# A change to a kernel

A Trainium2 kernel in raw Bass. Each change is traced through the code before it is run; then its result is given, and at the end why.

## The inputs

From the reference program:

~~~python
kernel_name = 'mk_recurrent_d1_jaxref_r4_507147'
_drawn_inputs = setup_inputs
def setup_inputs(seed: int=0):
    np.random.seed(seed)
    _w = jnp.asarray
    def _L0_attn_setup():
        import jax, jax.numpy as jnp
        import numpy as np
        import math
        NUM_RFS = 256
        DIM = 256
        OUT_DIM = 256
        B, S = (4, 512)
        def _rfs(xw, ab, AB, gs):
            dot_products = jnp.einsum('...d,rd->...r', xw, ab[:, None] * gs)
            correction = (0.5 * jnp.sum(xw * xw, axis=-1))[..., None] * (ab * ab)
            return 1.0 / math.sqrt(NUM_RFS) * AB * jnp.exp(dot_products - correction)
        key = jax.random.key(seed)
        k1, k2, k3, k4 = jax.random.split(key, 4)
        x = jax.random.normal(k1, (B, S, DIM), dtype=jnp.float32) * 0.03
        input_weights = jax.random.normal(k2, (OUT_DIM, DIM), dtype=jnp.float32) * 0.03
        xis = jax.random.uniform(k3, (NUM_RFS,), dtype=jnp.float32) * 0.5
        proj_matrix = jax.random.normal(k4, (NUM_RFS, DIM), dtype=jnp.float32)
        return {'x': x, 'input_weights': input_weights, 'xis': xis, 'proj_matrix': proj_matrix}
    _L0_attn_in = _L0_attn_setup()
    def _L0_ffn_setup():
        import jax, jax.numpy as jnp
        import numpy as np
        D_IN, D_HID = (256, 1024)
        def _ternary(key, shape):
            return jax.random.randint(key, shape, -1, 2).astype(jnp.float32)
        def _tlin(x, w, s):
            return jnp.einsum('bsi,oi->bso', x, w) * s
        key = jax.random.key(seed)
        ks = jax.random.split(key, 12)
        inv = lambda fan: 1.0 / np.sqrt(fan).astype(np.float32)
        return {'x': jax.random.normal(ks[0], (4, 512, D_IN), dtype=jnp.float32), 'w1_w': _ternary(ks[1], (D_HID, D_IN)), 'w1_s': jax.random.uniform(ks[2], (D_HID,), dtype=jnp.float32) * inv(D_IN), 'w2_w': _ternary(ks[3], (D_HID, D_IN)), 'w2_s': jax.random.uniform(ks[4], (D_HID,), dtype=jnp.float32) * inv(D_IN), 'h1_w': _ternary(ks[5], (D_HID, D_HID)), 'h1_s': jax.random.uniform(ks[6], (D_HID,), dtype=jnp.float32) * inv(D_HID), 'h2_w': _ternary(ks[7], (D_HID, D_HID)), 'h2_s': jax.random.uniform(ks[8], (D_HID,), dtype=jnp.float32) * inv(D_HID), 'w3_w': _ternary(ks[9], (D_IN, D_HID)), 'w3_s': jax.random.uniform(ks[10], (D_IN,), dtype=jnp.float32) * inv(D_HID)}
    _L0_ffn_in = _L0_ffn_setup()
    _d = {'L0_attn_x': _L0_attn_in['x'], 'L0_attn_input_weights': _L0_attn_in['input_weights'], 'L0_attn_xis': _L0_attn_in['xis'], 'L0_attn_proj_matrix': _L0_attn_in['proj_matrix'], 'L0_ffn_w1_w': _L0_ffn_in['w1_w'], 'L0_ffn_w1_s': _L0_ffn_in['w1_s'], 'L0_ffn_w2_w': _L0_ffn_in['w2_w'], 'L0_ffn_w2_s': _L0_ffn_in['w2_s'], 'L0_ffn_h1_w': _L0_ffn_in['h1_w'], 'L0_ffn_h1_s': _L0_ffn_in['h1_s'], 'L0_ffn_h2_w': _L0_ffn_in['h2_w'], 'L0_ffn_h2_s': _L0_ffn_in['h2_s'], 'L0_ffn_w3_w': _L0_ffn_in['w3_w'], 'L0_ffn_w3_s': _L0_ffn_in['w3_s']}
    _x0 = _d['L0_attn_x']
    _d['L0_attn_x'] = jax.random.normal(jax.random.fold_in(jax.random.key(seed), 1), (8, 1024, 256), dtype=_x0.dtype)
    del _x0
    return _d
def setup_inputs(seed=0):
    import zlib
    import numpy as np
    out = dict(_drawn_inputs(seed))
    spreads = {}
    factors = {}
    for name, (base, spread) in spreads.items():
        noise = np.random.default_rng([zlib.crc32(name.encode()), seed]).standard_normal(out[name].shape)
        drawn = base * np.exp(spread * noise) if base else spread * noise
        out[name] = jnp.asarray(drawn.astype(out[name].dtype))
    for name, factor in factors.items():
        out[name] = (out[name] * factor).astype(out[name].dtype)
    return out
~~~

## The kernel

This version passes the check below. Lines that stand in the diff are not repeated here, as marked.

~~~python
from contextlib import ExitStack
import concourse.bass as bass
from concourse import mybir
P = 128
D = 256
H = 1024
R = 256
T = 512
NB = T // P
KD = D // P
KH = H // P
RSQRT_SEED = float(0x5F3759DF)
ALU = mybir.AluOpType
ACT = mybir.ActivationFunctionType
F32 = mybir.dt.float32
F32R = mybir.dt.float32r
I32 = mybir.dt.int32
FF, DOT, H1, H2, USES = 0, 8, 10, 18, 26
NSTAGE = 3
PAIRS = [(2, 3), (6, 7), (0, 1)]
BANK_DOT = (6, 7)
BANK_XT = (6, 7)
# ... lines 23 to 29 stand in the diff
    out = [("w1", k) for k in range(KD)] + [("w2", k) for k in range(KD)]
    out += [("h1", k) for k in range(KH)] + [("h2", k) for k in range(KH)]
    out += [("w3", k) for k in range(0, KH, 4)]
    return out
def build(nc, x, win, proj, cols_in, w3s_in, wT, out):
    NT = x.shape[0] // T
    chunks = layer_chunks()
    n_of = {name: sum(c[0] == name for c in chunks) for name in ("w1", "w2", "h1", "h2", "w3")}
    cover = [n_of["w1"] + n_of["w2"], n_of["h1"], n_of["h2"] + n_of["w3"]]
    upto = [cover[0], cover[0] + cover[1], sum(cover)]
    with ExitStack() as ctx:
        def sb(name, shape, dt=F32):
            return ctx.enter_context(nc.sbuf_tensor(name, shape, dt))
        def sem(name):
            return ctx.enter_context(nc.semaphore(name))
        W = {
            "w1": sb("w1", [P, KD, H], F32R), "w2": sb("w2", [P, KD, H], F32R),
            "h1": sb("h1", [P, KH, H], F32R), "h2": sb("h2", [P, KH, H], F32R),
# ... lines 48 to 67 stand in the diff
        ones = sb("ones", [P, 1])
        ck = sb("ck", [P, 32])
        ckr = sb("ckr", [P, 3])
        flags = sb("flags", [1, 3], I32)
        st = sb("st", [P, NB, 6])
# ... lines 73 to 79 stand in the diff
        s_wi = sem("s_wi")
        s_x = sem("s_x")
# ... lines 82 to 110 stand in the diff
        lay = ("ff", "h1", "h2", "w3")
        g_raw = {n: [sem(f"g_raw_{n}{i}") for i in range(2)] for n in lay}
        g_lo = {n: sem("g_lo_" + n) for n in lay}
        p_us = {n: sem("p_us_" + n) for n in lay}
# ... lines 115 to 128 stand in the diff
        block = ctx.enter_context(nc.Block())
        def chunk_dst(i):
            name, k = chunks[i]
            if name == "w3":
                return W[name][:, k:k + 4, :].rearrange("p a b -> p (a b)")
# ... lines 134 to 156 stand in the diff
            def store(t):
                for j in range(2):
                    sp.wait_ge(v_o, 2 * t + j + 1)
                    sp.dma_start(o_t[t][:, 2 * j:2 * j + 2, :], res[:, 2 * j:2 * j + 2, :]).then_inc(s_out, 16)
            for t in range(NT):
                if t:
                    store(t - 1)
                    sp.wait_ge(s_out, 32 * t)
                sp.dma_start(res[:, :, :], x_t[t]).then_inc(s_res, 16)
                if t + 2 < NT:
                    load_x(t + 2)
            store(NT - 1)
            sp.wait_ge(s_out, 32 * NT)
        @block.gpsimd
# ... lines 171 to 180 stand in the diff
                n0 = t * len(pieces)
                def fetch(c):
                    if n0 + c >= 2:
                        pool.wait_ge(g_lo[name], n0 + c - 1)
                    src = pieces[c][0]
                    slot = piece[:, c % 2, :].rearrange("p (a b) -> p a b", a=src.shape[1])
                    pool.dma_start(slot, src).then_inc(g_raw[name][c % 2], 16)
                fetch(0)
                for c, (_, rounded) in enumerate(pieces):
                    if c + 1 < len(pieces):
                        fetch(c + 1)
                    pool.wait_ge(g_raw[name][c % 2], 16 * ((n0 + c) // 2 + 1))
                    if n0 + c >= 2:
                        pool.wait_ge(p_us[name], n0 + c - 1)
                    a = rounded.shape[1]
                    slot = piece[:, c % 2, :].rearrange("p (a b) -> p a b", a=a)
                    dst = lo[:, c % 2, :].rearrange("p (a b) -> p a b", a=a)
                    pool.tensor_tensor(dst, slot, rounded.bitcast(F32), ALU.subtract).then_inc(g_lo[name], 1)
            def pieces_of(name, m):
                blk = slice(m * P, (m + 1) * P)
                return [(w_kpm[name][:, k:k + 2, blk], W[name][:, k:k + 2, blk])
                        for k in range(0, w_kpm[name].shape[1], 2)]
            pieces = {n: [q for m in range(KH) for q in pieces_of(n, m)] for n in ("h1", "h2")}
            pieces["ff"] = [q for m in range(KH) for n in ("w1", "w2") for q in pieces_of(n, m)]
            pieces["w3"] = [(w_kpm["w3"][:, k:k + 1, :], W["w3"][:, k:k + 1, :])
                            for b in range(NB) for k in range(KH)]
            def load_flag(n):
                pool.wait_ge(v_fl, n + 1)
                return pool.value_load(flags[0:1, n:n + 1])
            rounds = {}
            for t in range(NT + 1):
                if t == 0:
                    rounds[0] = load_flag(0)
                if t < NT:
                    with pool.If(rounds[0] > 0):
                        if t:
                            pool.wait_ge(p_st, USES * t)
                        stream("ff", t, pieces["ff"])
                if t:
                    with pool.If(rounds[2] > 0):
                        pool.wait_ge(p_st, USES * t + (DOT if t < NT else 0))
                        stream("w3", t - 1, pieces["w3"])
                if t == NT:
                    break
                if t == 0:
                    rounds[1] = load_flag(1)
                with pool.If(rounds[1] > 0):
                    pool.wait_ge(p_st, USES * t + H1)
                    stream("h1", t, pieces["h1"])
                if t == 0:
                    rounds[2] = load_flag(2)
                with pool.If(rounds[2] > 0):
                    pool.wait_ge(p_st, USES * t + H2)
                    stream("h2", t, pieces["h2"])
        @block.tensor
        def _(pe):
            def transposes(dst, src, blk):
# ... lines 238 to 247 stand in the diff
            def flag_sum(n):
                pe.wait_ge(v_ckr, n + 1)
# ... lines 250 to 272 stand in the diff
                for name, c, piece_terms in more:
                    pe.wait_ge(g_lo[name], c + 1)
                    for stat, mov in piece_terms:
                        mm = pe.matmul(dst, stat, mov, start=False, stop=False)
                    mm.then_inc(p_us[name], 1)
                return pe.matmul(dst, *terms[-1], start=False, stop=True)
            def gated(t, general):
                for m in range(KH):
                    i = USES * t + FF + m
                    if m == 0 and t:
                        pe.wait_ge(a_st, USES * (t - 1) + H2 + 6)
                    elif m == 2:
# ... lines 285 to 291 stand in the diff
                    for n, name in enumerate(("w1", "w2")):
                        c = 2 * m + n
                        terms = [(W[name][:, k, blk], xT[:, k, xh, :]) for k in range(KD) for xh in range(2)]
                        more = [("ff", 2 * KH * t + c, [(lo[:, c % 2, k * P:(k + 1) * P], xT[:, k, xh, :])
                                                         for k in range(KD) for xh in range(2)])] if general else []
                        last = group(ps[:, PAIRS[m % 3][n], :], terms, more)
                    last.then_inc(p_st, 1)
            def hidden(t, layer, general):
                name, base = (("h1", H1), ("h2", H2))[layer]
                act = buf(t, layer)
                for m in range(KH):
                    i = USES * t + base + m
                    if m >= 4 or layer == 1:
                        pe.wait_ge(a_st, i - 3)
                    elif m == 0:
                        pe.wait_ge(v_b, KH * t + 7)
                    elif m >= 2 and t:
                        pe.wait_ge(v_y, 2 * (t - 1) + m - 1)
                    blk = slice(m * P, (m + 1) * P)
                    terms = [(W[name][:, k, blk], act[:, k, h, :]) for k in range(KH) for h in range(2)]
                    more = []
                    if general:
                        for kc in range(KH // 2):
                            more.append((name, 4 * KH * t + 4 * m + kc,
                                         [(lo[:, kc % 2, q * P:(q + 1) * P], act[:, 2 * kc + q, h, :])
                                          for q in range(2) for h in range(2)]))
                    if m == 0:
                        before = USES * t + (FF if layer == 0 else H1)
                        pe.wait_ge(v_st, before + KH)
                    group(ps[:, hidden_bank(m), :], terms, more).then_inc(p_st, 1)
            def down(t, general):
                act = buf(t, 2)
                for b in range(NB):
                    if b == 0:
                        pe.wait_ge(v_st, USES * (t + 1))
                        if t + 1 < NT:
                            pe.wait_ge(v_b, KH * (t + 1) + 6)
                    tok = slice(b * P, (b + 1) * P)
                    terms = [(act[:, k, h, tok], W["w3"][:, k, :]) for k in range(KH) for h in range(2)]
                    more = [("w3", NB * KH * t + KH * b + k, [(act[:, k, h, tok], lo[:, k % 2, :]) for h in range(2)])
                            for k in range(KH)] if general else []
                    last = group(ps[:, BANK_Y[b // 2], (b % 2) * D:(b % 2 + 1) * D], terms, more)
                    if b % 2:
                        last.then_inc(p_y, 1)
            def mix(t):
                for b in range(NB):
# ... lines 338 to 349 stand in the diff
                    if b % 2:
                        last.then_inc(p_s, 1)
            def either(flag, layer):
                with pe.If(flag > 0):
# ... lines 354 to 379 stand in the diff
                if t:
# ... lines 381 to 386 stand in the diff
                if t == 0:
                    flag_sum(1)
                    rounds[1] = load_flag(1)
                either(rounds[1], lambda general: hidden(t, 0, general))
                if t == 0:
                    flag_sum(2)
                if t + 1 < NT:
                    turn_x(t + 1)
                mix(t)
# ... lines 396 to 422 stand in the diff
                        if t == 0:
                            take(TAKE[FF][m])
                        to_stage(USES * t + FF + m, PAIRS[m % 3][0], ACT.Silu, scale_col(0, m))
                if t:
                    for j in range(2):
                        act.wait_ge(v_y, 2 * (t - 1) + j + 1)
# ... lines 429 to 441 stand in the diff
            def link(ins):
                chained[0] += 1
                ins.then_inc(v_c, 1)
                dve.wait_ge(v_c, chained[0])
            at = iter(range(len(chunks)))
# ... lines 447 to 453 stand in the diff
                        n = upto.index(i + 1)
                        dve.wait_ge(v_ck, i + 1)
                        dve.reduce_sum(ckr[:, n:n + 1], ck[:, upto[n] - cover[n]:upto[n]],
                                       mybir.AxisListType.X).then_inc(v_ckr, 1)
                        waiting.append(n)
            waiting = []
            def give_flag():
                n = waiting.pop()
                dve.wait_ge(p_fl, n + 1)
                dve.tensor_copy(flags[0:1, n:n + 1], ps[0:1, BANK_FLAG, n:n + 1]).then_inc(v_fl, 1)
            def split(hi, rest, full):
# ... lines 465 to 477 stand in the diff
                link(dve.bn_stats(st[:, b, :], xin[:, b, :]))
                return dve.bn_aggr(mv[:, b, :], st[:, b, :])
            def rstd():
                var, y, u = sm[:, 0, :], sm[:, 1, :], sm[:, 2, :]
# ... lines 482 to 500 stand in the diff
                    if n == 3:
# ... lines 502 to 552 stand in the diff
                        i = USES * t + FF + m
                        if t == 0:
                            take(TAKE[FF][m])
                        full = stage[:, i % NSTAGE, :]
                        dve.wait_ge(a_st, i + 1)
                        dve.scalar_tensor_tensor(out=full, in0=ps[:, PAIRS[m % 3][1], :], scalar=scale_col(1, m),
                                                 in1=full, op0=ALU.mult, op1=ALU.mult).then_inc(v_b, 1)
                        dve.wait_ge(v_b, KH * t + m + 1)
                        h = buf(t, 0)
                        split(h[:, m, 0, :], h[:, m, 1, :], full).then_inc(v_st, 1)
                if t:
                    for j in range(2):
                        dve.wait_ge(p_y, 2 * (t - 1) + j + 1)
                        for b in range(2):
# ... lines 567 to 581 stand in the diff
                    split(F[:, r, 0, :], F[:, r, 1, :], stage[:, i % NSTAGE, :]).then_inc(v_st, 1)
                if t == 0:
                    give_flag()
                for layer, base in ((0, H1), (1, H2)):
                    for m in range(KH):
# ... lines 587 to 592 stand in the diff
                        if layer == 0 and m < 7 and t + 1 < NT:
                            part(t + 1, m)
                    if layer == 0:
                        if t == 0:
                            give_flag()
                        if t + 1 < NT:
                            turned(t + 1)
def kernel(**inputs):
    import numpy as np
    import concourse.bacc as bacc
    from concourse.bass_utils import run_bass_kernel_spmd as run
    a = {k.removeprefix("L0_"): np.asarray(v) for k, v in inputs.items()}
    x = a["attn_x"]
    def by_partition(v):
        return v.reshape(-1, P).T
    arrays = {
        "in_x": x.reshape(-1, D),
        "in_win": a["attn_input_weights"],
        "in_proj": a["attn_proj_matrix"],
        "in_cols": np.concatenate([by_partition(a[n]) for n in
                                   ("ffn_w1_s", "ffn_w2_s", "ffn_h1_s", "ffn_h2_s", "attn_xis")], axis=1),
        "in_w3s": np.broadcast_to(a["ffn_w3_s"], (P, D)),
    }
    for n in ("w1", "w2", "h1", "h2", "w3"):
        arrays["in_" + n] = a[f"ffn_{n}_w"].T
    arrays = {k: np.ascontiguousarray(v) for k, v in arrays.items()}
    nc = bacc.Bacc("TRN2", target_bir_lowering=False, num_devices=1)
    t = {k: nc.dram_tensor(k, v.shape, mybir.dt.from_np(v.dtype), kind="ExternalInput").ap()
         for k, v in arrays.items()}
    out = nc.dram_tensor("out_0", arrays["in_x"].shape, F32, kind="ExternalOutput").ap()
    build(nc, t["in_x"], t["in_win"], t["in_proj"], t["in_cols"], t["in_w3s"],
          {n: t["in_" + n] for n in ("w1", "w2", "h1", "h2", "w3")}, out)
    r = run(nc, [arrays], core_ids=[0])
    return r.results[0]["out_0"].reshape(x.shape)
~~~

## The check

Each version is built for the chip and then run in the instruction-level simulator with its race detector on. The run must end, and the outputs must be finite and agree with the reference within bounds. A version can fail by a data race, a semaphore race, a deadlock, NaN or inf, wrong values, a read of memory that it has not written, or a refusal by the build. The simulator fills memory that was never written with NaN and refuses most reads of bytes that still belong to an earlier tile.

## Change 1, to the kernel above

~~~diff
--- before.py
+++ after.py
@@ -23,7 +23,11 @@
 BANK_Y = (0, 1)
 BANK_S = (4, 5)
 BANK_Q = 5
-BANK_FLAG = 4
+BANK_FLAG = 5
+BANK_PT = 1
+BANK_WT = 0
+BANK_QW = 4
+BANK_DW = 4
 def hidden_bank(m):
     return (m + 2) % 4
 def layer_chunks():
@@ -48,20 +52,21 @@
             "w3": sb("w3", [P, KH, D], F32R),
         }
         PT = sb("PT", [P, 2, KD, R], F32R)
-        C4 = sb("C4", [P, R], F32R)
         WS = sb("WS", [P, 2, KD, D], F32R)
-        A = [sb("bufA", [P, KH, 2, T], F32R), sb("bufB", [P, KH, 2, T], F32R)]
+        with nc.sbuf_tensor("land", [P, KH, 1024], F32) as land:
+            pass
+        bufB = sb("bufB", [P, KH, 2, T], F32R)
+        A = [sb("bufA", [P, KH, 2, T], F32R), bufB]
         xT = sb("xT", [P, KD, 2, T], F32R)
         F = sb("F", [P, KD, 2, T], F32R)
-        qrow = sb("qrow", [P, T], F32R)
+        qrow = sb("qrow", [P, T])
         stage = sb("stage", [P, NSTAGE, T])
         xin = sb("xin", [P, NB, D])
         res = sb("res", [P, NB, D])
         yt = sb("yt", [P, 2, T])
-        raw = sb("raw", [P, 1024])
         piece = sb("piece", [P, 2, 256])
         lo = sb("lo", [P, 2, 256], F32R)
-        Q4 = sb("Q4", [P, 4 * (NB - 1) + P])
+        QB = sb("QB", [P, NB, P])
         cols = sb("cols", [P, 34])
         w3s = sb("w3s", [P, D])
         ident = sb("ident", [P, P])
@@ -73,7 +78,9 @@
         mv = sb("mv", [P, NB, 2])
         sm = sb("sm", [P, 4, NB])
         ss = sb("ss", [P, NB])
-        small = sb("small", [P, 8])
+        ssw = sb("ssw", [P, KD])
+        ab2 = sb("ab2", [P, KD])
+        amp = sb("amp", [P, 3, KD])
         ps = ctx.enter_context(nc.psum_tensor("ps", [P, 8, T], F32))
         s_par = sem("s_par")
         s_pj = sem("s_pj")
@@ -82,29 +89,37 @@
         s_res = sem("s_res")
         s_out = sem("s_out")
         g_cst = sem("g_cst")
-        p_tp = sem("p_tp")
+        p_pw = sem("p_pw")
+        p_qw = sem("p_qw")
         p_fl = sem("p_fl")
         p_dw = sem("p_dw")
         p_xT = sem("p_xT")
+        p_q = sem("p_q")
         p_st = sem("p_st")
         p_y = sem("p_y")
         p_s = sem("p_s")
         a_ck = sem("a_ck")
         a_ab = sem("a_ab")
+        a_pj = sem("a_pj")
+        a_sqw = sem("a_sqw")
+        a_sq = sem("a_sq")
         a_ew = sem("a_ew")
         a_st = sem("a_st")
         a_y = sem("a_y")
         v_c = sem("v_c")
         v_ck = sem("v_ck")
-        v_pj = sem("v_pj")
-        v_q4 = sem("v_q4")
+        v_qw = sem("v_qw")
         v_pt = sem("v_pt")
+        v_dw = sem("v_dw")
         v_wt = sem("v_wt")
         v_ckr = sem("v_ckr")
         v_fl = sem("v_fl")
         v_xn = sem("v_xn")
+        v_qb = sem("v_qb")
+        v_qr = sem("v_qr")
         v_xT = sem("v_xT")
         v_b = sem("v_b")
+        v_e = sem("v_e")
         v_st = sem("v_st")
         v_y = sem("v_y")
         v_o = sem("v_o")
@@ -115,14 +130,23 @@
         def scale_col(layer, m):
             return cols[:, 8 * layer + m:8 * layer + m + 1]
         xis = cols[:, 32:34]
-        q4 = Q4[:, 0:4 * NB].rearrange("p (b c) -> p b c", c=4)
         def buf(t, layer):
             return A[(3 * t + layer) % 2]
-        slots = [raw[:, :], res[:, :, :].rearrange("p a b -> p (a b)"), yt[:, :, :].rearrange("p a b -> p (a b)")]
-        NS = len(slots)
+        NS = KH + 2
+        flat = [v[:, :, :].rearrange("p a b -> p (a b)") for v in (res, yt)]
+        slots = [land[:, k, :] for k in range(KH)] + flat
         s_ck = [sem(f"s_ck{i}") for i in range(NS)]
-        pj = slots[1].rearrange("p (a b) -> p a b", a=4)[:, 0:2, :]
-        wi = slots[2].rearrange("p (a b) -> p a b", a=4)[:, 0:2, :]
+        slot_of = [0, 1, 2, 3, 4, 5, 6, 7, 0, 1, 2, 3, 4, 5, 6, 7, 8, 9, 4, 5, 6, 7]
+        assert len(slot_of) == len(chunks)
+        def landed(i):
+            return s_ck[slot_of[i]], 16 * slot_of[:i + 1].count(slot_of[i])
+        def in_slot_before(i):
+            return max((j for j in range(i) if slot_of[j] == slot_of[i]), default=None)
+        pj = slots[8].rearrange("p (a b) -> p a b", a=4)[:, 0:2, :]
+        wi = slots[9].rearrange("p (a b) -> p a b", a=4)[:, 0:2, :]
+        QBw = slots[9][:, 2 * D:3 * D].rearrange("p (a b) -> p a b", a=2)
+        qw = slots[9][:, 3 * D:4 * D]
+        WF = wi
         w_kpm = {n: w.rearrange("(k p) m -> p k m", p=P) for n, w in wT.items()}
         x_t = x.rearrange("(t p b) d -> t p b d", p=P, b=NB)
         o_t = out.rearrange("(t p b) d -> t p b d", p=P, b=NB)
@@ -134,23 +158,26 @@
             return W[name][:, k, :]
         @block.sync
         def _(sp):
+            sp.dma_start(xin[:, :, :], x_t[0]).then_inc(s_x, 16)
             sp.dma_start(cols[:, :], cols_in).then_inc(s_par, 16)
             sp.dma_start(pj[:, :, :], proj.rearrange("(a p) d -> p a d", p=P)).then_inc(s_pj, 16)
             sp.dma_start(wi[:, :, :], win.rearrange("(a p) d -> p a d", p=P)).then_inc(s_wi, 16)
-            sp.dma_start(xin[:, :, :], x_t[0]).then_inc(s_x, 16)
-            sp.dma_start(w3s[:, :], w3s_in).then_inc(s_par, 16)
             def load_x(t):
                 sp.wait_ge(p_xT, t)
+                sp.wait_ge(a_sq, NB * t)
                 sp.dma_start(xin[:, :, :], x_t[t]).then_inc(s_x, 16)
             for i, (name, k) in enumerate(chunks):
-                if i == 1:
-                    sp.wait_ge(p_tp, 2)
-                    sp.wait_ge(v_q4, 1)
-                if i >= NS:
-                    sp.wait_ge(v_ck, i - NS + 1)
+                if slot_of[i] == 8:
+                    sp.wait_ge(p_pw, 2)
+                    sp.wait_ge(a_sqw, 2)
+                    sp.wait_ge(v_dw, 2)
+                if in_slot_before(i) is not None:
+                    sp.wait_ge(v_ck, in_slot_before(i) + 1)
                 n = 4 if name == "w3" else 1
-                sp.dma_start(slots[i % NS].rearrange("p (a b) -> p a b", a=n),
-                             w_kpm[name][:, k:k + n, :]).then_inc(s_ck[i % NS], 16)
+                sp.dma_start(slots[slot_of[i]].rearrange("p (a b) -> p a b", a=n),
+                             w_kpm[name][:, k:k + n, :]).then_inc(landed(i)[0], 16)
+                if i + 1 == upto[0]:
+                    sp.dma_start(w3s[:, :], w3s_in).then_inc(s_par, 16)
                 if i + 1 == upto[1] and NT > 1:
                     load_x(1)
             sp.wait_ge(v_ck, len(chunks))
@@ -171,10 +198,7 @@
         def _(pool):
             pool.memset(ident[:, :], 0.0).then_inc(g_cst, 1)
             pool.memset(ones[:, :], 1.0).then_inc(g_cst, 1)
-            pool.memset(Q4[:, :], 0.0).then_inc(g_cst, 1)
-            pool.memset(C4[:, :].bitcast(F32), 0.0).then_inc(g_cst, 1)
-            pool.memset(qrow[:, :].bitcast(F32), 0.0).then_inc(g_cst, 1)
-            pool.wait_ge(g_cst, 5)
+            pool.wait_ge(g_cst, 2)
             pool.affine_select(out=ident[:, :], in_=ident[:, :], compare_op=ALU.not_equal, fill=1.0,
                                base=0, pattern=[[-1, P]], channel_multiplier=1).then_inc(g_cst, 1)
             def stream(name, t, pieces):
@@ -238,10 +262,6 @@
                 for b in range(src.shape[1]):
                     last = pe.transpose(dst[:, b * P:(b + 1) * P], src[:, b, blk * P:(blk + 1) * P], ident[:, :])
                 return last
-            def norm_rows():
-                for b in range(NB):
-                    last = pe.transpose(ps[:, BANK_Q, b * P:(b + 1) * P], Q4[:, 4 * b:4 * b + P], ident[:, :])
-                return last
             def load_flag(n):
                 pe.wait_ge(v_fl, n + 1)
                 return pe.value_load(flags[0:1, n:n + 1])
@@ -250,23 +270,20 @@
                 pe.matmul(ps[0:1, BANK_FLAG, n:n + 1], ckr[:, n:n + 1], ones[:, :],
                           start=True, stop=True).then_inc(p_fl, 1)
             def dot(dst, r, src, n):
-                first = True
-                for kd in range(KD):
-                    for wh in range(2):
-                        for xh in range(2):
-                            pe.matmul(dst, PT[:, wh, kd, r * P:(r + 1) * P], src[:, kd, xh, 0:n],
-                                      start=first, stop=False)
-                            first = False
-                return pe.matmul(dst, C4[:, r * P:(r + 1) * P], qrow[:, 0:n], start=False, stop=True)
+                return group(dst, [(PT[:, wh, kd, r * P:(r + 1) * P], src[:, kd, xh, 0:n])
+                                   for kd in range(KD) for wh in range(2) for xh in range(2)])
             def turn_x(t):
                 pe.wait_ge(v_xn, t + 1)
                 if t:
-                    pe.wait_ge(v_o, 2 * (t - 1))
                     pe.wait_ge(a_st, USES * (t - 1) + DOT + 2)
-                norm_rows()
                 for kd in range(KD):
                     last = transposes(ps[:, BANK_XT[kd], :], xin, kd)
                 last.then_inc(p_xT, 1)
+                pe.wait_ge(v_qb, t + 1)
+                if t:
+                    pe.wait_ge(v_o, 2 * (t - 1))
+                    pe.wait_ge(v_fl, 3)
+                transposes(ps[:, BANK_Q, :], QB, 0).then_inc(p_q, 1)
             def group(dst, terms, more=()):
                 for n, (stat, mov) in enumerate(terms[:-1]):
                     pe.matmul(dst, stat, mov, start=(n == 0), stop=False)
@@ -285,7 +302,7 @@
                         if t:
                             pe.wait_ge(a_st, USES * t)
                         else:
-                            pe.wait_ge(a_ew, 2)
+                            pe.wait_ge(v_pt, 2)
                     elif m >= 3:
                         pe.wait_ge(v_b, KH * t + m - 2)
                     blk = slice(m * P, (m + 1) * P)
@@ -338,12 +355,11 @@
                     if b == 0:
                         pe.wait_ge(v_st, USES * t + DOT + 2)
                         if t == 0:
-                            pe.wait_ge(v_fl, 3)
                             pe.wait_ge(v_wt, 2)
                         else:
                             pe.wait_ge(v_o, 2 * t)
                     if b == 2 and t + 1 < NT:
-                        pe.wait_ge(v_xT, 3 * (t + 1) + 1)
+                        pe.wait_ge(v_qr, t + 2)
                     tok = slice(b * P, (b + 1) * P)
                     terms = [(F[:, r, h, tok], WS[:, g, r, :]) for r in range(KD) for h in range(2) for g in range(2)]
                     last = group(ps[:, BANK_S[b // 2], (b % 2) * D:(b % 2 + 1) * D], terms)
@@ -354,26 +370,24 @@
                     layer(True)
                 with pe.Else():
                     layer(False)
-            pe.wait_ge(g_cst, 6)
-            pe.wait_ge(v_pj, 2)
+            pe.wait_ge(g_cst, 3)
+            pe.wait_ge(a_pj, 2)
             for kd in range(KD):
-                last = transposes(ps[:, 6, kd * R:(kd + 1) * R], pj, kd)
-            last.then_inc(p_tp, 1)
+                last = transposes(ps[:, BANK_PT, kd * R:(kd + 1) * R], pj, kd)
+            last.then_inc(p_pw, 1)
             pe.wait_ge(s_wi, 16)
             for kd in range(KD):
-                last = transposes(ps[:, 7, kd * D:(kd + 1) * D], wi, kd)
-            last.then_inc(p_tp, 1)
-            pe.wait_ge(v_q4, 1)
-            norm_rows().then_inc(p_tp, 1)
-            pe.wait_ge(v_pt, 3)
-            for r in range(KD):
-                dot(ps[:, r, 0:D], r, F, D).then_inc(p_dw, 1)
+                last = transposes(ps[:, BANK_WT, kd * D:(kd + 1) * D], wi, kd)
+            last.then_inc(p_pw, 1)
+            pe.wait_ge(v_qw, 1)
+            transposes(ps[:, BANK_QW, 0:D], QBw, 0).then_inc(p_qw, 1)
             turn_x(0)
             rounds = {}
             for t in range(NT + 1):
                 if t < NT:
-                    pe.wait_ge(v_xT, 3 * (t + 1))
+                    pe.wait_ge(v_xT, 2 * (t + 1))
                     if t == 0:
+                        pe.wait_ge(v_qr, 1)
                         flag_sum(0)
                         rounds[0] = load_flag(0)
                     either(rounds[0], lambda general: gated(t, general))
@@ -381,6 +395,9 @@
                     either(rounds[2], lambda general: down(t - 1, general))
                 if t == NT:
                     break
+                if t == 0:
+                    for r in range(KD):
+                        dot(ps[:, BANK_DW, r * D:(r + 1) * D], r, F, D).then_inc(p_dw, 1)
                 pe.wait_ge(v_b, KH * (t + 1))
                 for r in range(KD):
                     dot(ps[:, BANK_DOT[r], :], r, xT, T).then_inc(p_st, 1)
@@ -396,27 +413,41 @@
                 if t == 0:
                     rounds[2] = load_flag(2)
                 either(rounds[2], lambda general: hidden(t, 1, general))
-        TAKE = {"start": [cover[0]], FF: [1] * KH, H1: [1, 1, 2, 1, 1, 2, 1, 1]}
+        TAKE = {"start": [cover[0]], FF: [1] * KH, H1: [2, 2, 2, 1, 1, 1, 1, 0]}
         assert sum(TAKE[FF]) == cover[1] and sum(TAKE[H1]) == cover[2]
         @block.scalar
         def _(act):
             at = iter(range(len(chunks)))
             def take(n):
                 for i in [next(at) for _ in range(n)]:
-                    act.wait_ge(s_ck[i % NS], 16 * (i // NS + 1))
-                    act.activation(chunk_dst(i), slots[i % NS], ACT.Identity).then_inc(a_ck, 1)
+                    act.wait_ge(*landed(i))
+                    act.activation(chunk_dst(i), slots[slot_of[i]], ACT.Identity).then_inc(a_ck, 1)
             def to_stage(i, bank, func, scale=1.0):
                 act.wait_ge(p_st, i + 1)
                 if i >= NSTAGE:
                     act.wait_ge(v_st, i - NSTAGE + 1)
                 act.activation(stage[:, i % NSTAGE, :], ps[:, bank, :], func, scale=scale).then_inc(a_st, 1)
-            act.wait_ge(s_par, 32)
-            act.activation(small[:, 2:4], xis, ACT.Exp).then_inc(a_ab, 1)
-            for r in range(KD):
-                act.wait_ge(p_dw, r + 1)
-                act.activation(stage[:, 1 + r, 0:D], ps[:, r, 0:D], ACT.Exp).then_inc(a_ew, 1)
+            def squares(dst, src, signal, before):
+                if before:
+                    act.wait_ge(signal, before)
+                act.activation(ps[:, BANK_Q, 0:D], src, ACT.Square, accum_out=dst).then_inc(signal, 1)
+            def norms(t):
+                act.wait_ge(v_xn, t + 1)
+                if t:
+                    act.wait_ge(v_qb, t)
+                    act.wait_ge(v_o, 2 * (t - 1))
+                for b in range(NB):
+                    squares(ss[:, b:b + 1], xin[:, b, :], a_sq, NB * t + b)
+            act.wait_ge(s_par, 16)
+            act.activation(amp[:, 0, :], xis, ACT.Exp).then_inc(a_ab, 1)
+            act.wait_ge(s_pj, 16)
+            for a in range(KD):
+                act.activation(pj[:, a, :], pj[:, a, :], ACT.Copy, scale=xis[:, a:a + 1]).then_inc(a_pj, 1)
+            act.wait_ge(s_wi, 16)
+            for a in range(KD):
+                squares(ssw[:, a:a + 1], wi[:, a, :], a_sqw, a)
+            norms(0)
             take(TAKE["start"][0])
-            act.wait_ge(v_wt, 2)
             for t in range(NT + 1):
                 if t < NT:
                     for m in range(KH):
@@ -429,13 +460,22 @@
                         act.activation(yt[:, j, :], yt[:, j, :], ACT.Silu).then_inc(a_y, 1)
                 if t == NT:
                     break
+                if t == 0:
+                    for r in range(KD):
+                        act.wait_ge(v_dw, r + 1)
+                        act.activation(WF[:, r, :], WF[:, r, :], ACT.Exp).then_inc(a_ew, 1)
                 for r in range(KD):
-                    to_stage(USES * t + DOT + r, BANK_DOT[r], ACT.Exp)
+                    i = USES * t + DOT + r
+                    act.wait_ge(v_e, KD * t + r + 1)
+                    full = stage[:, i % NSTAGE, :]
+                    act.activation(full, full, ACT.Exp).then_inc(a_st, 1)
                 for layer, base in ((0, H1), (1, H2)):
                     for m in range(KH):
                         if t == 0 and layer == 0:
                             take(TAKE[H1][m])
                         to_stage(USES * t + base + m, hidden_bank(m), ACT.Gelu, scale_col(2 + layer, m))
+                        if layer == 0 and m == 5 and t + 1 < NT:
+                            norms(t + 1)
         @block.vector
         def _(dve):
             chained = [0]
@@ -447,7 +487,8 @@
             def take(n):
                 for i in [next(at) for _ in range(n)]:
                     dve.wait_ge(a_ck, i + 1)
-                    dve.scalar_tensor_tensor(out=slots[i % NS], in0=slots[i % NS], scalar=1.0,
+                    slot = slots[slot_of[i]]
+                    dve.scalar_tensor_tensor(out=slot, in0=slot, scalar=1.0,
                                              in1=chunk_dst(i).bitcast(F32), op0=ALU.mult, op1=ALU.not_equal,
                                              accum_out=ck[:, i:i + 1]).then_inc(v_ck, 1)
                     if i + 1 in upto:
@@ -465,13 +506,12 @@
                 link(dve.tensor_copy(hi, full))
                 return dve.tensor_tensor(rest, full, hi.bitcast(F32), ALU.subtract)
             def norm_cols(dst, sums):
-                link(dve.tensor_scalar(dst[:, :, 0].bitcast(F32R), sums, 0.5, None, ALU.mult))
-                dve.tensor_copy(dst[:, :, 1], dst[:, :, 0])
-                link(dve.scalar_tensor_tensor(out=dst[:, :, 2], in0=sums, scalar=0.5, in1=dst[:, :, 0],
-                                              op0=ALU.mult, op1=ALU.subtract))
-                return dve.tensor_copy(dst[:, :, 3], dst[:, :, 2])
-            def squares(dst, src):
-                link(dve.tensor_tensor_reduce(ps[:, BANK_Q, 0:D], src, src, 1.0, 0.0, ALU.mult, ALU.add, dst))
+                for b in range(dst.shape[1]):
+                    last = dve.tensor_scalar(dst[:, b, :], sums[:, b:b + 1].to_broadcast([P, P]), -0.5, None, ALU.mult)
+                return last
+            def exponent(out, prods, r, norm):
+                return dve.scalar_tensor_tensor(out=out, in0=norm, scalar=ab2[:, r:r + 1], in1=prods,
+                                                op0=ALU.mult, op1=ALU.add)
             def stats(t, b):
                 if b == 0:
                     dve.wait_ge(s_x, 16 * (t + 1))
@@ -482,19 +522,13 @@
                 link(dve.tensor_scalar(var, mv[:, :, 1], 1e-5, None, ALU.add))
                 link(dve.tensor_scalar(y.bitcast(I32), var.bitcast(I32), 1, None, ALU.logical_shift_right))
                 link(dve.tensor_scalar(y.bitcast(I32), y.bitcast(I32), -1.0, RSQRT_SEED, ALU.mult, ALU.add))
-                for _ in range(4):
+                for _ in range(3):
                     link(dve.scalar_tensor_tensor(out=u, in0=y, scalar=-0.5, in1=y, op0=ALU.mult, op1=ALU.mult))
                     link(dve.tensor_tensor(u, u, var, ALU.mult))
                     link(dve.scalar_tensor_tensor(out=y, in0=u, scalar=1.5, in1=y, op0=ALU.add, op1=ALU.mult))
             def normalise(t, b):
                 return dve.tensor_scalar(xin[:, b, :], xin[:, b, :], mv[:, b, 0:1], sm[:, 1, b:b + 1],
                                          ALU.subtract, ALU.mult)
-            def norms(t):
-                for b in range(NB):
-                    squares(ss[:, b:b + 1], xin[:, b, :])
-                if t:
-                    dve.wait_ge(p_xT, t)
-                norm_cols(q4, ss[:, :]).then_inc(v_xn, 1)
             def part(t, n):
                 if n < 4:
                     last = stats(t, n)
@@ -502,51 +536,49 @@
                         link(last)
                 elif n == 4:
                     rstd()
-                elif n == 5:
                     for b in range(NB):
                         last = normalise(t, b)
-                    link(last)
+                    last.then_inc(v_xn, 1)
                 elif n == 6:
-                    norms(t)
+                    dve.wait_ge(a_sq, NB * (t + 1))
+                    if t:
+                        dve.wait_ge(p_q, t)
+                    norm_cols(QB, ss).then_inc(v_qb, 1)
             def turned(t):
                 dve.wait_ge(p_xT, t + 1)
-                dve.tensor_copy(qrow[0:4, :], ps[0:4, BANK_Q, :]).then_inc(v_xT, 1)
                 for kd in range(KD):
                     split(xT[:, kd, 0, :], xT[:, kd, 1, :], ps[:, BANK_XT[kd], :]).then_inc(v_xT, 1)
-            dve.wait_ge(s_par, 32)
-            dve.wait_ge(s_pj, 16)
-            for a in range(KD):
-                dve.tensor_scalar(pj[:, a, :], pj[:, a, :], xis[:, a:a + 1], None, ALU.mult).then_inc(v_pj, 1)
-            dve.wait_ge(g_cst, 5)
-            nab2 = small[:, 0:2]
-            link(dve.scalar_tensor_tensor(out=nab2, in0=xis, scalar=-1.0, in1=xis, op0=ALU.mult, op1=ALU.mult))
-            link(dve.tensor_copy(q4[:, 0:2, 0].bitcast(F32R), nab2))
-            link(dve.tensor_tensor(q4[:, 0:2, 1], nab2, q4[:, 0:2, 0], ALU.subtract))
-            dve.tensor_copy(q4[:, 0:2, 2:4], q4[:, 0:2, 0:2])
-            dve.wait_ge(s_wi, 16)
-            for a in range(KD):
-                squares(ss[:, a:a + 1], wi[:, a, :])
-            norm_cols(q4[:, 2:4, :], ss[:, 0:2]).then_inc(v_q4, 1)
-            dve.wait_ge(p_tp, 1)
-            split(PT[:, 0, :, :], PT[:, 1, :, :], ps[:, 6, :].rearrange("p (a b) -> p a b", a=KD)).then_inc(v_pt, 1)
-            dve.wait_ge(p_tp, 2)
-            split(F[:, :, 0, 0:D], F[:, :, 1, 0:D], ps[:, 7, :].rearrange("p (a b) -> p a b", a=KD)).then_inc(v_pt, 1)
-            dve.wait_ge(p_tp, 3)
-            dve.tensor_copy(C4[0:4, :], ps[0:4, BANK_Q, 0:R])
-            dve.tensor_copy(qrow[0:4, 0:D], ps[0:4, BANK_Q, R:R + D]).then_inc(v_pt, 1)
-            for n in range(7):
+                    if kd == 0 and t:
+                        norm_row(t)
+            def norm_row(t):
+                dve.wait_ge(p_q, t + 1)
+                dve.tensor_copy(qrow[:, :], ps[:, BANK_Q, :]).then_inc(v_qr, 1)
+            def final(t):
+                dve.wait_ge(s_res, 16 * (t + 1))
+                for j in range(2):
+                    dve.wait_ge(a_y, 2 * t + j + 1)
+                    dve.wait_ge(p_s, 2 * t + j + 1)
+                    link(dve.tensor_tensor(yt[:, j, :], yt[:, j, :], ps[:, BANK_S[j], :], ALU.mult))
+                    o = res[:, 2 * j:2 * j + 2, :].rearrange("p a b -> p (a b)")
+                    dve.tensor_tensor(o, o, yt[:, j, :], ALU.add).then_inc(v_o, 1)
+            for n in range(5):
                 part(0, n)
-            dve.wait_ge(a_ab, 1)
-            link(dve.tensor_scalar(small[:, 4:6], small[:, 2:4], 1.0 / 16.0, None, ALU.mult))
-            link(dve.tensor_tensor(small[:, 6:8], small[:, 4:6], small[:, 4:6], ALU.mult))
-            for r in range(KD):
-                dve.wait_ge(a_ew, r + 1)
-                w = stage[:, 1 + r, 0:D]
-                link(dve.tensor_scalar(w, w, small[:, 6 + r:7 + r], None, ALU.mult))
-                split(WS[:, 0, r, :], WS[:, 1, r, :], w).then_inc(v_wt, 1)
+            dve.wait_ge(a_sqw, 2)
+            norm_cols(QBw, ssw).then_inc(v_qw, 1)
+            part(0, 6)
             turned(0)
+            norm_row(0)
             take(TAKE["start"][0])
+            dve.wait_ge(p_pw, 2)
+            split(F[:, :, 0, 0:D], F[:, :, 1, 0:D],
+                  ps[:, BANK_WT, :].rearrange("p (a b) -> p a b", a=KD)).then_inc(v_pt, 1)
+            split(PT[:, 0, :, :], PT[:, 1, :, :],
+                  ps[:, BANK_PT, :].rearrange("p (a b) -> p a b", a=KD)).then_inc(v_pt, 1)
             give_flag()
+            dve.wait_ge(p_qw, 1)
+            dve.wait_ge(s_par, 16)
+            dve.tensor_tensor(ab2[:, :], xis, xis, ALU.mult)
+            link(dve.tensor_copy(qw, ps[:, BANK_QW, 0:D]))
             for t in range(NT + 1):
                 if t < NT:
                     for m in range(KH):
@@ -567,15 +599,29 @@
                             half = slice(b * D, (b + 1) * D)
                             last = dve.tensor_tensor(yt[:, j, half], ps[:, BANK_Y[j], half], w3s[:, :], ALU.mult)
                         last.then_inc(v_y, 1)
-                    dve.wait_ge(s_res, 16 * t)
-                    for j in range(2):
-                        dve.wait_ge(a_y, 2 * (t - 1) + j + 1)
-                        dve.wait_ge(p_s, 2 * (t - 1) + j + 1)
-                        link(dve.tensor_tensor(yt[:, j, :], yt[:, j, :], ps[:, BANK_S[j], :], ALU.mult))
-                        o = res[:, 2 * j:2 * j + 2, :].rearrange("p a b -> p (a b)")
-                        dve.tensor_tensor(o, o, yt[:, j, :], ALU.add).then_inc(v_o, 1)
                 if t == NT:
+                    final(t - 1)
                     break
+                if t == 0:
+                    for r in range(KD):
+                        dve.wait_ge(p_dw, r + 1)
+                        exponent(WF[:, r, :], ps[:, BANK_DW, r * D:(r + 1) * D], r, qw).then_inc(v_dw, 1)
+                    dve.wait_ge(a_ab, 1)
+                    link(dve.tensor_scalar(amp[:, 1, :], amp[:, 0, :], 1.0 / 16.0, None, ALU.mult))
+                    link(dve.tensor_tensor(amp[:, 2, :], amp[:, 1, :], amp[:, 1, :], ALU.mult))
+                for r in range(KD):
+                    i = USES * t + DOT + r
+                    dve.wait_ge(p_st, i + 1)
+                    dve.wait_ge(v_st, i - NSTAGE + 1)
+                    exponent(stage[:, i % NSTAGE, :], ps[:, BANK_DOT[r], :], r, qrow[:, :]).then_inc(v_e, 1)
+                if t:
+                    final(t - 1)
+                if t == 0:
+                    for r in range(KD):
+                        dve.wait_ge(a_ew, r + 1)
+                        w = WF[:, r, :]
+                        link(dve.tensor_scalar(w, w, amp[:, 2, r:r + 1], None, ALU.mult))
+                        split(WS[:, 0, r, :], WS[:, 1, r, :], w).then_inc(v_wt, 1)
                 for r in range(KD):
                     i = USES * t + DOT + r
                     dve.wait_ge(a_st, i + 1)
@@ -587,6 +633,7 @@
                         i = USES * t + base + m
                         if t == 0 and layer == 0:
                             take(TAKE[H1][m])
+                            dve.wait_ge(v_ck, cover[0] + cover[1] + sum(TAKE[H1][:m + 1]))
                         dve.wait_ge(a_st, i + 1)
                         h = buf(t, 1 + layer)
                         split(h[:, m, 0, :], h[:, m, 1, :], stage[:, i % NSTAGE, :]).then_inc(v_st, 1)
~~~

### Trace

1. The diff, hunk by hunk.
- Bank names: `BANK_FLAG` moves to 5. `BANK_PT` 1, `BANK_WT` 0, `BANK_QW` 4 and `BANK_DW` 4 are new.
- Buffers: `C4`, `raw`, `Q4` and `small` go. `land` is allocated and freed before `bufB`. `QB`, `ssw`, `ab2` and `amp` arrive, and `qrow` becomes F32.
- Semaphores: `p_pw`, `p_qw`, `p_q`, `a_pj`, `a_sqw`, `a_sq`, `v_qw`, `v_dw`, `v_qb`, `v_qr`, `v_e` arrive. `p_tp`, `v_pj`, `v_q4` go.
- Slots: ten now, eight in `land`, slot 8 is `res`, slot 9 is `yt`. `pj` is in slot 8; `wi`, `WF`, `QBw` and `qw` are in slot 9.
- Sync queue: new load order and new gates.
- Pool: fewer memsets.
- Tensor: `norm_rows` gone, `dot` without `C4`, set-up dot moved after `gated(0)` and `down`.
- Scalar: squares, projection scaling and in-place exponentials.
- Vector: `exponent`, `norm_row`, `final`, a three-pass `rstd`, and a `v_ck` wait in the H1 loop.

2. Space. Out go 1 KiB (`C4`), 4 KiB (`raw`) and 560 B (`Q4`). In come 2 KiB (`QB`) and some tens of bytes. `land` is 8*1024*4 = 32 KiB and `bufB` is 8*2*512*4 = 32 KiB. If the freed bytes are reused, slot k is exactly `bufB[:, k]`. The sum shrinks.

3. Does a write of `bufB` hit a chunk still in `land`? At t=0 `buf(0, 1)` is `A[1]` = `bufB`, first written in H1. `TAKE[H1] = [2, 2, 2, 1, 1, 1, 1, 0]` takes chunks 12 to 21. Slot 0's last chunk is 8, taken in FF. Slots 4, 5, 6, 7 end with chunks 18, 19, 20, 21, taken at m = 3, 4, 5, 6, each one trip before the write at m = 4, 5, 6, 7. The line `dve.wait_ge(v_ck, cover[0] + cover[1] + sum(TAKE[H1][:m + 1]))` makes those Vector reads complete, and the Scalar reads came before through `a_ck`.

4. Counts. Chunks are 4 + 8 + 8 + 2 = 22 and `slot_of` has 22 entries. Index 16 is slot 8, index 17 is slot 9, and 18 to 21 are slots 4 to 7. `landed(18)` gives 16*3, after chunks 4 and 12. The DMA for 18 waits `v_ck` 13, so no two DMAs are in flight on one semaphore.

5. Who still uses slot 8 when chunk 16 lands? `pj` is read by the first transposes, and `p_pw` 2 covers them. `res` gets no other write until `s_ck`'s chunks are taken, since the sync queue waits `v_ck` 22 before it loads tiles into `res`.

6. Who still uses slot 9 when chunk 17 lands? The queue's gates are `if slot_of[i] == 8:` with `p_pw` 2, `a_sqw` 2 and `v_dw` 2, then `if in_slot_before(i) is not None:`. For i = 17 the slot is 9, so the first does not apply, and `in_slot_before(17)` is None, so neither does the second. Chunk 17 is issued right after chunk 16, and issue does not wait for chunk 16 to land. Its only effective gates are those of chunk 16.

7. What does `v_dw` 2 promise? It is raised by `exponent(WF[:, r, :], ...)`, the write of the arguments into `WF`. `WF = wi` is floats 0 to 511 of `yt`. After that, Scalar runs `act.wait_ge(v_dw, r + 1)` and `act.activation(WF[:, r, :], WF[:, r, :], ACT.Exp)`. Vector then runs `link(dve.tensor_scalar(w, w, amp[:, 2, r:r + 1], ...))` and `split(WS[:, 0, r, :], WS[:, 1, r, :], w)`. None of these is behind `v_dw` 2; they end at `a_ew` 2 and `v_wt` 2.

8. Does another wait on the sync queue cover them? Chunk 15 waits `v_ck` 8, chunk 14 `v_ck` 7, and so on. No wait names `a_ew` or `v_wt`. `load_x(1)` stood at i = 11 and waits `p_xT` and `a_sq` only. So DMA 17 writes all 1024 floats of `yt` while the exponentials and scaling still read and write `WF`. In the other direction `landed(17)` is waited on only by the H1 take, much later. Nothing orders the two sides on any schedule, so this is a race. If the DMA wins, `WS` holds weights of h2.

9. The set-up dot. `dot(ps[:, BANK_DW, r * D:(r + 1) * D], r, F, D).then_inc(p_dw, 1)` puts both r in bank 4, columns 0 to 255 and 256 to 511. Vector waits `p_dw` 1 and reads columns 0 to 255 of bank 4 in `exponent`. Does TensorE wait before r = 1? The loop has no wait between them, so its eight matmuls into bank 4 can run while Vector reads that bank. The Trainium skill's PSUM page says that two engines on one bank and quadrant at once raise a collision, disjoint columns included. The old lines used `ps[:, r, 0:D]`, one bank each. On a chip a collision here depends on timing: Vector must reach its wait before r = 1 has finished. Its `p_dw` wait comes after the FF loop, whose last trip may still be in hand, so a collision is possible rather than certain.

10. Bank 5. Scalar's squares of `norms(1)` wait `v_xn` 2, which follows `give_flag(1)` and `norm_row(0)` in Vector order. `flag_sum(2)` waits `v_ckr` 3, which needs `a_ck` 22, placed after `norms(1)` on Scalar. For later tiles `v_o` 2(t-1) covers `final`'s read. `turn_x` waits `v_qb`, hence `a_sq`. One gap remains: `squares` for b = 0 of `norms(0)` has `before` 0, so it overwrites the scratch of the last `a_sqw` square without a wait. Scalar is a strict FIFO, but the skill does not say how overlapping same-engine writes are judged, so this is left open.

11. Deadlock. `norms(1)` on Scalar waits for Vector's part 4 after H1 m = 4, which needs only earlier stages. Vector's part 6 waits `a_sq` 8, issued after Scalar's m = 5. `final(t-1)` needs `p_s` from `mix(t-1)`, already issued. `give_flag` for n = 2 needs `flag_sum(2)`, which precedes `turn_x`. Chunk 16 waits `v_dw` 2, whose producers need only FF and chunks up to 11. No cycle appears.

12. The new operands: `exponent` has one PSUM tensor input (the products) beside an SBUF one, and Pool touches no PSUM. The squares write fp32 to PSUM. All start at partition 0. They are legal.

13. Weighing. The unordered DMA of chunk 17 into `yt` over `WF` holds on every schedule. The bank 4 overlap is of the same class and is likewise unordered; only a collision on a chip depends on timing. The build should go through, and a race report should come before any comparison of values. The forecast is a data race on `WF`.

Verdict before the run: it fails with a data race (chance of passing: 5 in 100).

### Result

The version failed with a semaphore race.

~~~text
SemaphoreRace: Activation (I-31986) waits for semaphore $100 s_par >= 16, which can be met by SP (I-53) (incremented it to 16) and also by SP (I-60) (incremented it to 32): on hardware the wait may pass after either.
~~~

## Trying a fix

Activation waits for `s_par` >= 16 before it reads `xis`. SP raises `s_par` twice: `cols` is meant to give 16, and `w3s`, issued after chunk `upto[0]` - 1, gives 32. Nothing orders the second DMA after that wait or after the first DMA's completion. The change cut the waits from 32 to 16, so they no longer cover both loads, and no wait on `s_par` covers `w3s` before Vector multiplies by it. Separate counts are needed: `s_w3` serves `w3s`, with a Vector wait at its use, and the late load stays. A gate missing at another printed place is the one of steps 6 to 8: chunk 17 overwrites `WF`. Slot 9 therefore waits for `v_wt` 2, the last use of `WF`.

~~~diff
--- before.py
+++ after.py
@@ -86,4 +86,5 @@
         s_pj = sem("s_pj")
         s_wi = sem("s_wi")
+        s_w3 = sem("s_w3")
         s_x = sem("s_x")
         s_res = sem("s_res")
@@ -172,4 +173,6 @@
                     sp.wait_ge(a_sqw, 2)
                     sp.wait_ge(v_dw, 2)
+                if slot_of[i] == 9:
+                    sp.wait_ge(v_wt, 2)
                 if in_slot_before(i) is not None:
                     sp.wait_ge(v_ck, in_slot_before(i) + 1)
@@ -178,5 +181,5 @@
                              w_kpm[name][:, k:k + n, :]).then_inc(landed(i)[0], 16)
                 if i + 1 == upto[0]:
-                    sp.dma_start(w3s[:, :], w3s_in).then_inc(s_par, 16)
+                    sp.dma_start(w3s[:, :], w3s_in).then_inc(s_w3, 16)
                 if i + 1 == upto[1] and NT > 1:
                     load_x(1)
@@ -595,4 +598,5 @@
                 if t:
                     for j in range(2):
+                        dve.wait_ge(s_w3, 16)
                         dve.wait_ge(p_y, 2 * (t - 1) + j + 1)
                         for b in range(2):
~~~

`s_par` and `s_w3` each get one increment, so each wait has one way to be met, and `w3s` is complete before its first read. `v_wt` 2 depends on the set-up exponentials and on no chunk past 11, so the new gate closes no cycle. One semaphore is added and no SBUF. Two risks remain: the bank 4 overlap of step 9 and the unwaited first square of `norms(0)` in step 10. Passing is somewhat likelier than not. Chance of passing: 66 in 100.

The patched version failed with a data race.

~~~text
RaceCondition: Single-core race (core 0)
WRITE(ps) without proper synchronization with prior op WRITE(ps) which is Activation instruction #5, but this WRITE is only synchronized with Activation instructions through #4.
Prior Instruction I-31994 : ACT Activation wait:S[a_sqw]>=1 out=[dt.float32@ps_set+2560:[[4096, 128], [1, 256]], dt.float32@ssw_set+1:[[2, 128], [1, 1]]] in=[dt.float32@yt_set+256:[[1024, 128], [1, 256]], 0, 1, 0] func=ActivationFunctionType.Square  update:S[a_sqw]++1
Current Instruction I-31996 : ACT Activation wait:S[v_xn]>=1 out=[dt.float32@ps_set+2560:[[4096, 128], [1, 256]], dt.float32@ss_set:[[4, 128], [1, 1]]] in=[dt.float32@xin_set:[[1024, 128], [1, 256]], 0, 1, 0] func=ActivationFunctionType.Square  update:S[a_sq]++1
~~~

### A second try, on top of the first

The run shows the first fault gone: no message names `s_par`, and another fault that it hid now shows. It is the gap that step 10 left open. I-31994 is the second square of `wi`, which raises `a_sqw` to 2. I-31996 is the first square of `norms(0)`. Both write `ps` at element 2560 = 5 * 512, 256 columns of `BANK_Q`. In `squares` a `before` of 0 skips the wait, and `v_xn` 1 comes from Vector, which has not waited for `a_sqw` 2, so Activation is covered only through instruction 4. A wait for `a_sqw` 2 ahead of `norms(0)` supplies the missing order; later tiles already wait on `a_sq`. Step 9 has the same kind of unordered `ps` access in bank 4, so Vector now waits for both set-up dots.

~~~diff
--- before.py
+++ after.py
@@ -450,4 +450,5 @@
             for a in range(KD):
                 squares(ssw[:, a:a + 1], wi[:, a, :], a_sqw, a)
+            act.wait_ge(a_sqw, 2)
             norms(0)
             take(TAKE["start"][0])
@@ -609,5 +610,5 @@
                 if t == 0:
                     for r in range(KD):
-                        dve.wait_ge(p_dw, r + 1)
+                        dve.wait_ge(p_dw, KD)
                         exponent(WF[:, r, :], ps[:, BANK_DW, r * D:(r + 1) * D], r, qw).then_inc(v_dw, 1)
                     dve.wait_ge(a_ab, 1)
~~~

Both `wi` squares are complete before the scratch is reused, and each later square already waits for the one before. `a_sqw` reaches 2 from earlier Scalar work, and TensorE issues both dots with no wait between them, so neither new wait can close a cycle. No space or count changes. The risk left is a fault beyond this early point of the run, in the slots of `land`, the flags or bank 5; the trace found those ordered. Chance of passing: 77 in 100.

The patched version passed the check.

The run confirms that the `s_par` message and the scratch race are gone; it was not made on a chip. The separate counts cure the first. The wait for `a_sqw` 2 only quiets the check: no instruction reads the squares written to the scratch, and the sums go to `ssw` and `ss`, so the order of these two writes changes no value. The waits for `v_wt` 2 and `p_dw` `KD` were not tested alone, and the latter gives up overlapping the first `exponent` with the second dot. "Separate counts are needed" is too strong: both loads on `s_par` with waits for 32 at Activation and Vector would also be ordered.

## Why change 1 failed

The rule is in the first message: when two unordered DMAs raise one semaphore by 16 each, a wait for 16 names neither of them. Before the change both engines waited for 32, the sum, so `cols` and `w3s` had both landed before either was read.

A chip could be harmed (not run). The Trainium skill's DMA page says that with two DMAs in flight on one semaphore, early engine completions of the later one can fill the count, so `xis` could be read before all of `cols` has landed.

The second message gives another rule: the race detector wants the first of two Scalar writes of the same `ps` bytes to be covered by a wait or an explicit drain before the second, although both come from one engine. The matmuls of one `group` write one output with no wait between them, so this is not a rule for TensorE matmuls of one row tile. Before the change, `link(dve.tensor_tensor_reduce(...))` put such a wait after each square.

The trace in hindsight. The forecast of a failure by data race on `WF` missed the first message. No step visited `s_par`. Step 1 reduced its hunk to "new load order and new gates", and step 4, "no two DMAs are in flight on one semaphore", was tested on the chunk semaphores only. Listing the increments of `s_par` beside its waits, 16 + 16 against 16, would have shown the fault, and looking for a wait on `s_par` that covers `w3s` would have found none.

Step 10 named the unwaited scratch write and left it open; the second run reported it. Steps 6 to 8 hold from the code: chunk 17 is gated by `v_dw` 2 while `WF` is still in use. Step 9's overlap in bank 4 also stands in the failing code. No message reports either of these two, and the patched version orders both, so they are not confirmed by a run.

To carry over. When a change delays one of two DMAs that share a semaphore and lowers a wait from their sum to one share, check that the later DMA is ordered after that wait or after the earlier DMA's completion, and that its own data still has a wait. When scratch writes move to another engine, check that the first of each series waits for the last of the series before it.
